# A change to a kernel

A Trainium2 kernel in raw Bass. Each change is traced through the code before it is run; then its result is given, and at the end why.

## The inputs

From the reference program:

~~~python
kernel_name = 'mk_adj_ffn_d4_adj_r2_d029d0'
~~~

The reference program's inputs, by name, type and shape:

~~~text
x: float32 [32, 256, 128]
adj: float32 [256, 256]
L0_gnn_W1: float32 [128, 128]
L0_gnn_b1: float32 [128]
L0_gnn_W2: float32 [128, 128]
L0_gnn_b2: float32 [128]
L0_ffn_gate_w: float32 [128, 8]
L0_ffn_gate_b: float32 [8]
L0_ffn_W1: float32 [8, 128, 256]
L0_ffn_b1: float32 [8, 256]
L0_ffn_W2: float32 [8, 256, 128]
L0_ffn_b2: float32 [8, 128]
L1_gnn_W1: float32 [256, 128]
L1_gnn_b1: float32 [256]
L1_gnn_g1: float32 [256]
L1_gnn_be1: float32 [256]
L1_gnn_W2: float32 [128, 256]
L1_gnn_b2: float32 [128]
L1_gnn_g2: float32 [128]
L1_gnn_be2: float32 [128]
L1_ffn_W_gat: float32 [128, 16]
L1_ffn_att_src: float32 [4, 4]
L1_ffn_att_dst: float32 [4, 4]
L1_ffn_b_gat: float32 [16]
L1_ffn_ln_gamma: float32 [16]
L1_ffn_ln_beta: float32 [16]
L1_ffn_W1: float32 [4, 128, 256]
L1_ffn_b1: float32 [4, 256]
L1_ffn_W2: float32 [4, 256, 128]
L1_ffn_b2: float32 [4, 128]
L1_ffn_edge_index: int32 [2, 524288]
L2_gnn_Wg0: float32 [128, 128]
L2_gnn_bg0: float32 [128]
L2_gnn_Wg1: float32 [128, 128]
L2_gnn_bg1: float32 [128]
L2_gnn_Wih: float32 [4, 512, 128]
L2_gnn_Whh: float32 [4, 512, 128]
L2_gnn_bih: float32 [4, 512]
L2_gnn_bhh: float32 [4, 512]
L2_ffn_router_w1: float32 [128, 64]
L2_ffn_router_b1: float32 [64]
L2_ffn_router_w2: float32 [64, 6]
L2_ffn_router_b2: float32 [6]
L2_ffn_expert_w1: float32 [6, 128, 128]
L2_ffn_expert_b1: float32 [6, 128]
L2_ffn_expert_w2: float32 [6, 128, 128]
L2_ffn_expert_b2: float32 [6, 128]
L2_ffn_expert_w3: float32 [6, 128, 128]
L2_ffn_expert_b3: float32 [6, 128]
L3_gnn_W_lin: float32 [128, 128]
L3_gnn_W_val: float32 [128, 128]
L3_gnn_a: float32 [4, 32]
L3_gnn_W_out: float32 [128, 128]
L3_gnn_src: int32 [256]
L3_gnn_dst: int32 [256]
L3_ffn_Wg: float32 [128, 8]
L3_ffn_bg: float32 [8]
L3_ffn_bias: float32 [8]
L3_ffn_W1: float32 [8, 128, 256]
L3_ffn_b1: float32 [8, 256]
L3_ffn_W2: float32 [8, 256, 128]
L3_ffn_b2: float32 [8, 128]
~~~

## The kernel

This version passes the check below. Parts that the changes do not touch are left out, as marked.

~~~python
from contextlib import ExitStack
import numpy as np
import concourse.bass as bass
from concourse import mybir
P = 128
B, N, D = 32, 256, 128
HALF = N // P
TOK = B * N
T = TOK // P
GRP = 4
NG = T // GRP
COLS = GRP * P
# ... lines 13 to 19 left out
AX = mybir.AxisListType
class Chain:
    def __init__(self, eng, sem, start=0):
        self.eng, self.sem, self.start, self.n = eng, sem, start, 0
    def __call__(self, ins, lag=0):
        self.free(ins)
        self.eng.wait_ge(self.sem, self.start + self.n - lag)
    def free(self, ins):
        self.n += 1
        ins.then_inc(self.sem, 1)
# ... lines 30 to 36 left out
    def sb(self, name, shape, dt=F32):
        return self.ctx.enter_context(self.nc.sbuf_tensor(f"{self.tag}_{name}", shape, dt))
# ... lines 39 to 42 left out
    def sems(self, *names):
        return [self.sem(n) for n in names]
# ... lines 45 to 50 left out
    g.ones = s.sb("ones", [P, P])
# ... lines 52 to 55 left out
    g.fidx = s.sb("fidx", [P, N])
# ... lines 57 to 82 left out
            def _(sp):
                src = x_in.rearrange("b (h p) d -> p (b h) d", p=P)
                sp.dma_start(g.x[:, 0:T // 2, :], src[:, 0:T // 2, :]).then_inc(loaded, 16)
                sp.dma_start(g.x[:, T // 2:T, :], src[:, T // 2:T, :]).then_inc(loaded, 16)
                sp.wait_ge(loaded, 32)
# ... lines 88 to 92 left out
            def _(sp):
                dst = out.rearrange("b (h p) d -> p (b h) d", p=P)
                sp.dma_start(dst[:, 0:T // 2, :], g.x[:, 0:T // 2, :]).then_inc(stored, 16)
                sp.dma_start(dst[:, T // 2:T, :], g.x[:, T // 2:T, :]).then_inc(stored, 16)
                sp.wait_ge(stored, 32)
# ... lines 98 to 106 left out
        ring = s.sb("ring", [P, 2, GRP, P]) if xn is None else None
        tp = s.ps("tp", [P, 2, COLS])
        stats_done, aggr_done, std_done, dve_step, norm_ready, dve_xn, act_xn, transposed, copied, loaded = s.sems(
            "stats_done", "aggr_done", "std_done", "dve_step", "norm_ready", "dve_xn", "act_xn", "transposed", "copied", "loaded")
# ... lines 111 to 115 left out
                def _(sp):
                    for dst, src in loads:
                        sp.dma_start(dst, src, allow_slow_non_contiguous=True).then_inc(loaded, 16)
                    sp.wait_ge(loaded, 16 * len(loads))
# ... lines 120 to 168 left out
    for sel, m, src in ((sel1, m1, l), (sel2, m2, tmp)):
# ... lines 170 to 187 left out
        rr = s.sb("rr", [P, T])
# ... lines 189 to 306 left out
        py = s.ps("py", [P, 2, GRP, P])
# ... lines 308 to 358 left out
    E, _, H = W1.shape
# ... lines 360 to 375 left out
            def _(sp):
                for dst, src in pairs:
                    sp.dma_start(dst, src, allow_slow_non_contiguous=True).then_inc(loaded, 16)
                sp.wait_ge(loaded, 16 * len(pairs))
# ... lines 380 to 385 left out
        py = s.ps("py", [P, 2, GRP, P])
# ... lines 387 to 450 left out
            def _(pe):
                for n, (dst, src) in enumerate(jobs):
                    if n >= 2:
                        pe.wait_ge(copied, n - 1)
                    q, p = dst.shape
                    nc.tensor.transpose(tp[0:q, n % 2, 0:p], src, g.ident[0:p, 0:p]).then_inc(turned, 1)
            @block.scalar
            def _(act):
                for n, (dst, src) in enumerate(jobs):
                    act.wait_ge(turned, n + 1)
                    q, p = dst.shape
                    nc.scalar.activation(dst, tp[0:q, n % 2, 0:p], ACT.Copy).then_inc(copied, 1)
# ... lines 463 to 478 left out
            def _(act):
                with act.Fori(0, NG // 4) as quad:
                    for j in range(4):
                        i = quad * 4 + j
                        act.wait_ge(summed, i + 1)
                        nc.scalar.activation(outT[:, bass.ds(quad * (4 * COLS) + j * COLS, COLS)], acc[:, j, :],
                                             func).then_inc(moved, 1)
def linear_T(nc, g, tag, ins, W, outs, func, bias):
    K, M = len(ins), len(outs)
    with Scope(nc, tag) as s:
# ... lines 489 to 491 left out
        with nc.Block() as block:
# ... lines 493 to 505 left out
            def _(act):
                with act.Fori(0, NG // per) as turn:
                    for j in range(per):
                        cols = bass.ds(turn * (per * COLS) + j * COLS, COLS)
                        for m in range(M):
                            act.wait_ge(done, turn * 4 + j * M + m + 1)
                            nc.scalar.activation(outs[m][:, cols], acc[:, j * M + m, :], func,
                                                 bias=bias[:, m:m + 1]).then_inc(moved, 1)
def to_tokens(nc, g, tag, inT, W, bias, dst, add=False):
# ... lines 515 to 561 left out
            def _(dve):
                for i in range(B // GRP):
                    dve.wait_ge(done, i + 1)
                    for nh in range(HALF):
                        dst = xv[:, bass.ts(i, GRP), nh, :]
                        last = nc.vector.tensor_tensor(dst, dst, acc[:, i % 2, nh, :, :], ALU.add)
                    last.then_inc(added, 1)
# ... lines 569 to 576 left out
        stats_done, aggr_done, std_done, dve_step, affine_ready, applied = s.sems(
            "stats_done", "aggr_done", "std_done", "dve_step", "affine_ready", "applied")
# ... lines 579 to 624 left out
        dve_step, deg_done, root_done, diag_done, row_done = s.sems("dve_step", "deg_done", "root_done", "diag_done", "row_done")
# ... lines 626 to 647 left out
            def _(act):
                act.wait_ge(deg_done, 1)
                nc.scalar.activation(dinv[:, :], dinv[:, :], ACT.Sqrt).then_inc(root_done, 1)
            @block.tensor
            def _(pe):
                pe.wait_ge(diag_done, HALF)
                for h in range(HALF):
                    last = nc.tensor.matmul(drow[:, bass.ts(h, P)], g.ones[:, :], tmp[:, h, 0:P], start=True, stop=True)
                last.then_inc(row_done, 1)
def lstm_skips(nc, g, tag, hT, WihT, WhhT, bias):
    MAXW = B * (N // 2)
    with Scope(nc, tag) as s:
# ... lines 660 to 665 left out
        gates_mm, gates_act, cell_done, tanh_done, state_done, dve_step = s.sems(
# ... lines 667 to 669 left out
        for p in range(1, 5):
            bb = {1: 2, 2: 4, 3: 4, 4: 8}[p]
# ... lines 672 to 675 left out
        for n, (p, st, b0, bb) in enumerate(work):
            start_of[(p, st, b0)] = n
        def view(buf, n):
            p, st, b0, bb = work[n]
            nw = N // p
            return buf[:, b0 * nw:(b0 + bb) * nw]
        def nodes(n, st):
            p, _, b0, bb = work[n]
# ... lines 684 to 687 left out
        def last_writer(n):
            p, st, b0, bb = work[n]
# ... lines 690 to 694 left out
        with nc.Block() as block:
# ... lines 696 to 712 left out
            def _(act):
                def tanh_cell(n):
                    act.wait_ge(cell_done, n + 1)
                    src = view(cst, n) if work[n][0] > 1 else wide(fc[:, n % 2, :], n)
                    nc.scalar.activation(wide(tc_[:, n % 2, :], n), src, ACT.Tanh).then_inc(tanh_done, 1)
                for n, (p, st, b0, bb) in enumerate(work):
# ... lines 719 to 721 left out
                    for k, f in enumerate((ACT.Sigmoid, ACT.Sigmoid, ACT.Tanh, ACT.Sigmoid)):
                        last = nc.scalar.activation(wide(gt[:, n % 2, k, :], n), wide(acc[:, n % 2, k, :], n), f,
                                                    bias=bias[:, p - 1, k:k + 1])
# ... lines 725 to 729 left out
            def _(dve):
                link = Chain(dve, dve_step)
                def cell(n):
                    p, st, b0, bb = work[n]
# ... lines 734 to 742 left out
                def state(n):
                    p, st, b0, bb = work[n]
# ... lines 745 to 759 left out
def sum_bias(nc, tag, a, b):
    with Scope(nc, tag) as s:
        summed = s.sem("summed")
        with nc.Block() as block:
            @block.vector
            def _(dve):
                nc.vector.tensor_tensor(a, a, b, ALU.add).then_inc(summed, 1)
def lstm_weights(nc, g, tag, Wih, Whh, bih, bhh, WihT, WhhT, bias):
    NP, G4, _ = Wih.shape
# ... lines 769 to 781 left out
HEADS, EXP = 4, 4
HE = HEADS * EXP
ROWS = HE + HEADS
SUB = 8
SHIFT_ROOM = 70.0
def leaky(nc, link, out, z, slope=0.2):
    link(nc.vector.scalar_tensor_tensor(out, z, slope, z, ALU.mult, ALU.max))
def gat_scores(nc, g, tag, xnT, W_gat, att_src, att_dst, b_gat, ln_g, ln_b, edges, scores):
    EDG = edges.shape[1]
    C = EDG // P
    LAST = TOK - 1
    TURN = 2 * SUB
# ... lines 794 to 797 left out
    with Scope(nc, tag) as s:
        rows = s.sb("rows", [P, T, ROWS])
# ... lines 800 to 806 left out
        with Scope(nc, tag + "n") as n:
# ... lines 808 to 815 left out
            (loaded, h_done, dve_step, top_done, topall_done, rows_done, stored, last_loaded, exp_in,
             exp_out) = n.sems("loaded", "h_done", "dve_step", "top_done", "topall_done", "rows_done", "stored",
                               "last_loaded", "exp_in", "exp_out")
            with nc.Block() as block:
                @block.sync
                def _(sp):
# ... lines 822 to 824 left out
                    sp.dma_start(table_s.rearrange("(t p) c -> p t c", p=P), rows[:, :, :]).then_inc(stored, 16)
# ... lines 826 to 829 left out
                def _(pe):
                    for t in range(T):
                        last = nc.tensor.matmul(ph[:, t, :], xnT[:, bass.ts(t, P)], W_gat, start=True, stop=True)
                    last.then_inc(h_done, 1)
                @block.gpsimd
                def _(pool):
                    pool.wait_ge(top_done, 1)
                    nc.gpsimd.partition_all_reduce(topall[:, :], top[:, :], P, bass.bass_isa.ReduceOp.max).then_inc(topall_done, 1)
# ... lines 838 to 869 left out
                def _(act):
                    for k, w in enumerate((wself, wlast)):
                        act.wait_ge(exp_in, k + 1)
                        nc.scalar.activation(w[:, :, :], w[:, :, :], ACT.Exp).then_inc(exp_out, 1)
        with Scope(nc, tag + "e") as e:
            src = e.sb("src", [P, C + TURN], I32)
# ... lines 876 to 881 left out
            with Scope(nc, tag + "k") as k:
# ... lines 883 to 885 left out
                loaded, dve_step, cnt_done, cntall_done = k.sems("loaded", "dve_step", "cnt_done", "cntall_done")
                with nc.Block() as block:
                    @block.sync
                    def _(sp):
                        sp.dma_start(src[:, 0:C], edges[0, :].rearrange("(p c) -> p c", p=P)).then_inc(loaded, 16)
                        sp.dma_start(dst[:, 0:C], edges[1, :].rearrange("(p c) -> p c", p=P)).then_inc(loaded, 16)
# ... lines 892 to 917 left out
                    def _(pool):
                        pool.wait_ge(cnt_done, 1)
                        nc.gpsimd.partition_all_reduce(cntall[:, :], cnt[:, :], P, bass.bass_isa.ReduceOp.max).then_inc(cntall_done, 1)
            with Scope(nc, tag + "p") as k:
# ... lines 922 to 927 left out
                (marks, dve_step, rep_done, zero_done, hot_ready, hot_used, hist_done) = k.sems(
                    "marks", "dve_step", "rep_done", "zero_done", "hot_ready", "hot_used", "hist_done")
                with nc.Block() as block:
                    @block.gpsimd
                    def _(pool):
                        nc.gpsimd.iota(rep[:, :, :], [[1, P], [0, TURN]], base=0, channel_multiplier=0,
                                       allow_small_or_imprecise_dtypes=True).then_inc(rep_done, 1)
                        nc.gpsimd.memset(zeros[:, :], 0.0).then_inc(zero_done, 1)
                    @block.vector
                    def _(dve):
                        kf = key[:, :].bitcast(F32)
                        pf = packed[:, :].bitcast(F32)
                        STEPS = 6
# ... lines 941 to 950 left out
                        with dve.Fori(0, C // (2 * TURN)) as i:
                            for j in range(2):
# ... lines 953 to 956 left out
                                nc.vector.tensor_tensor(ohh[:, j, :, :], rep[:, 0:T, :],
                                                        dhigh[:, cols].unsqueeze(1).to_broadcast([P, T, TURN]),
                                                        ALU.is_equal).then_inc(hot_ready, 1)
# ... lines 960 to 974 left out
            with Scope(nc, tag + "s") as k:
# ... lines 976 to 986 left out
                (marks, dve_step, split_done, idx_ready, exp_in, exp_out, hot_ready, hot_used,
                 sums_done, loop_step) = k.sems("marks", "dve_step", "split_done", "idx_ready", "exp_in", "exp_out",
                                                "hot_ready", "hot_used", "sums_done", "loop_step")
                gathered = k.sems("gathered0", "gathered1")
                load = lambda eng: eng.value_load(turns_i[0:1, 0:1], min_val=1, max_val=C // TURN)
                with nc.Block() as block:
                    @block.vector
                    def _(dve):
# ... lines 995 to 1008 left out
                        STEPS = 2 * (4 + 2 * SUB)
# ... lines 1010 to 1058 left out
                    def _(act):
                        turns = load(act)
                        with act.Fori(0, turns) as i:
                            for j in range(2):
                                act.wait_ge(exp_in, i * 2 + j + 1)
                                nc.scalar.activation(ex[:, j, :, :], ex[:, j, :, :], ACT.Exp).then_inc(exp_out, 1)
# ... lines 1065 to 1083 left out
        with Scope(nc, tag + "f") as f:
            num = f.sb("num", [P, T, HEADS, EXP])
            den = f.sb("den", [P, T, HEADS])
# ... lines 1087 to 1090 left out
            loaded, dve_step, root_in, root_out = f.sems("loaded", "dve_step", "root_in", "root_out")
            with nc.Block() as block:
                @block.sync
                def _(sp):
                    for k, src_v in enumerate((b_gat, ln_g, ln_b)):
                        sp.dma_start(vec[:, k, :], src_v.partition_broadcast(P)).then_inc(loaded, 16)
                @block.scalar
                def _(act):
                    act.wait_ge(root_in, 1)
                    nc.scalar.activation(v[:, :], v[:, :], ACT.Sqrt, bias=g.eps5[:, :], scale=1.0 / HE).then_inc(root_out, 1)
                @block.vector
                def _(dve):
                    link = Chain(dve, dve_step)
                    flat = lambda x: x[:, :, :, :].rearrange("p t h e -> p t (h e)")
# ... lines 1105 to 1128 left out
                    dve.sem_inc(root_in, 1)
                    dve.wait_ge(root_out, 1)
# ... lines 1131 to 1137 left out
def edge_attention(nc, g, tag, W_lin, W_val, a, W_out, src, dst):
# ... lines 1139 to 1141 left out
    with Scope(nc, tag) as s:
# ... lines 1143 to 1155 left out
        with Scope(nc, tag + "i") as k:
            pa = k.ps("pa", [P, EC, N])
            tmp = k.sb("tmp", [P, EC, N])
            loaded, zeroed, dve_step, hot_done, gathered, log_in, log_out, amat_loaded = k.sems(
                "loaded", "zeroed", "dve_step", "hot_done", "gathered", "log_in", "log_out", "amat_loaded")
            with nc.Block() as block:
# ... lines 1162 to 1194 left out
                def _(pe):
                    pe.wait_ge(hot_done, 1)
                    for c in range(EC):
                        for h in range(HALF):
                            last = nc.tensor.matmul(pa[:, c, :], hot_n[:, 0, h, bass.ts(c, P)], g.adj[:, h, :],
                                                    start=(h == 0), stop=(h == HALF - 1))
                    last.then_inc(gathered, 1)
                @block.scalar
                def _(act):
                    act.wait_ge(log_in, 1)
                    nc.scalar.activation(lg[:, :], lg[:, :], ACT.Ln, bias=eps8[:, :]).then_inc(log_out, 1)
# ... lines 1206 to 1217 left out
        with Scope(nc, tag + "m") as k:
# ... lines 1219 to 1229 left out
            (dve_step, leaky_done, dots_done, sc_done, turned, exp_in, exp_out, ex_turned, ex_copied, sum_done,
             loop_step) = k.sems("dve_step", "leaky_done", "dots_done", "sc_done", "turned", "exp_in", "exp_out",
                                 "ex_turned", "ex_copied", "sum_done", "loop_step")
            JT = 16
            with nc.Block() as block:
                @block.vector
                def _(dve):
# ... lines 1237 to 1248 left out
                    STEPS = JT + 1
# ... lines 1250 to 1270 left out
                def _(act):
                    act.wait_ge(exp_in, 1)
                    nc.scalar.activation(ex[:, :], ex[:, :], ACT.Exp).then_inc(exp_out, 1)
# ... lines 1274 to 1296 left out
LEVELS = 5
POINTS = 39
PASSES = 3
EPS = 2.0 ** -24
LARGE = 2.0 ** 50
def laplacian(nc, g, tag, Bm):
    with Scope(nc, tag) as s:
# ... lines 1304 to 1307 left out
        half = s.sb("half", [P, HALF])
        drow = s.ps("drow", [P, N])
        dve_step, deg_done, root_done, diag_done, row_done = s.sems("dve_step", "deg_done", "root_done", "diag_done", "row_done")
        with nc.Block() as block:
# ... lines 1312 to 1341 left out
            def _(act):
                act.wait_ge(deg_done, 1)
                nc.scalar.activation(dinv[:, :], dinv[:, :], ACT.Sqrt).then_inc(root_done, 1)
            @block.tensor
            def _(pe):
                pe.wait_ge(diag_done, HALF)
                for h in range(HALF):
                    last = nc.tensor.matmul(drow[:, bass.ts(h, P)], g.ones[:, :], tmp[:, h, 0:P], start=True, stop=True)
                last.then_inc(row_done, 1)
def tridiagonalise(nc, g, tag, Bm, As, VV):
    STRIP = 32
    with Scope(nc, tag) as s:
# ... lines 1354 to 1360 left out
        sq = s.sb("sq", [P, N])
# ... lines 1362 to 1375 left out
        (masks, zeroed, init, marks, dstep, x_ready, squared, root_done, v_ready, av_done, row_done) = s.sems(
            "masks", "zeroed", "init", "marks", "dstep", "x_ready", "squared", "root_done", "v_ready", "av_done", "row_done")
        columns = ((below, ALU.is_gt, 0), (sub, ALU.is_equal, -1), (eye, ALU.is_equal, 0))
        rows = ((stair, ALU.is_gt, 1 - N), (hot, ALU.is_equal, -N))
# ... lines 1380 to 1382 left out
        with nc.Block() as block:
# ... lines 1384 to 1417 left out
            def _(act):
                for first, end, hs, c0 in phases:
                    times = unroll(first, end)
                    with act.Fori(first // times, end // times) as turn:
                        for u in range(times):
# ... lines 1423 to 1429 left out
                            nc.scalar.activation(w["root"], w["n2"], ACT.Sqrt).then_inc(root_done, 1)
            @block.vector
            def _(dve):
# ... lines 1433 to 1456 left out
                for first, end, hs, c0 in phases:
                    STEPS = 21 + 3 * len(hs)
                    W = N - c0
                    h0 = hs[0]
                    base = count
                    times = unroll(first, end)
                    with dve.Fori(first // times, end // times) as turn:
                        for u in range(times):
# ... lines 1465 to 1467 left out
                            at, nxt = bass.ds(i, 1), bass.ds(i + 1, 1)
# ... lines 1469 to 1507 left out
def apply_reflections(nc, g, tag, VV, X):
    SQUARINGS = 7
    with Scope(nc, tag) as s:
        VT = s.sb("VT", [P, HALF, N])
        L = s.sb("L", [P, HALF, P])
# ... lines 1513 to 1515 left out
        G = s.sb("G", [P, HALF, P])
# ... lines 1517 to 1524 left out
        mm_done, dve_step, low_done, ready = s.sems("mm_done", "dve_step", "low_done", "ready")
        with nc.Block() as block:
            @block.gpsimd
            def _(pool):
                nc.gpsimd.affine_select(out=low[:, :], in_=g.ones[:, :], compare_op=ALU.is_gt, fill=0.0, base=0,
                                        pattern=[[-1, P]], channel_multiplier=1).then_inc(low_done, 1)
# ... lines 1531 to 1610 left out
def tridiagonal_rows(nc, g, tag, As, dL, eL):
    with Scope(nc, tag) as s:
# ... lines 1613 to 1615 left out
        masks, zeroed, picked, rows_done, dve_step = s.sems("masks", "zeroed", "picked", "rows_done", "dve_step")
        with nc.Block() as block:
            @block.gpsimd
            def _(pool):
                for k in range(2):
                    nc.gpsimd.affine_select(out=pick[:, k, :, :], in_=As[:, :, :], compare_op=ALU.is_equal, fill=0.0,
                                            base=-k, pattern=[[P, HALF], [-1, N]], channel_multiplier=1).then_inc(picked, 1)
            @block.tensor
            def _(pe):
                pe.wait_ge(picked, 2)
                for k in range(2):
                    for h in range(HALF):
                        last = nc.tensor.matmul(row[:, k, :], g.ones[:, :], pick[:, k, h, :], start=(h == 0), stop=(h == 1))
                last.then_inc(rows_done, 1)
# ... lines 1630 to 1646 left out
def eigenvalues(nc, g, tag, dL, eL, lam):
    F = HALF * POINTS
    INNER = 17
    with Scope(nc, tag) as s:
# ... lines 1651 to 1654 left out
        ne2 = s.sb("ne2", [P, N])
# ... lines 1656 to 1660 left out
        part = s.sb("part", [P, F])
# ... lines 1662 to 1671 left out
        dve_step, kk_done, sums_done, total_done = s.sems("dve_step", "kk_done", "sums_done", "total_done")
        with nc.Block() as block:
            @block.gpsimd
            def _(pool):
                nc.gpsimd.iota(kk[:, :], [[0, HALF], [1, POINTS]], base=1, channel_multiplier=0,
                               allow_small_or_imprecise_dtypes=True).then_inc(kk_done, 1)
                nc.gpsimd.iota(kk0[:, :], [[1, F]], base=1, channel_multiplier=F,
                               allow_small_or_imprecise_dtypes=True).then_inc(kk_done, 1)
            @block.tensor
            def _(pe):
                pe.wait_ge(sums_done, 1)
                nc.tensor.matmul(total[:, :], g.ones[:, :], sums[:, :], start=True, stop=True).then_inc(total_done, 1)
            @block.vector
            def _(dve):
# ... lines 1686 to 1700 left out
                STEPS = 4 * INNER - 2 + 11
                TURNS = (N - 1) // INNER
                for turn in range(PASSES):
# ... lines 1704 to 1713 left out
                    base = link.n
                    with dve.Fori(0, TURNS) as j:
# ... lines 1716 to 1733 left out
                        inner.free(tt(cnt[:, :], cnt[:, :], part[:, :], ALU.add))
                        inner(nc.vector.tensor_copy(pos[:, 0, :], pos[:, INNER, :]))
                        assert inner.n == STEPS, inner.n
                    link.n = base + STEPS * TURNS
                    if turn == 0:
                        for k in range(0, N, J):
                            wide = [P, J, F]
                            link(tt(below[:, :, :], cnt[:, :].unsqueeze(1).to_broadcast(wide),
                                    g.fidx[:, k:k + J].unsqueeze(2).to_broadcast(wide), ALU.is_le))
                            link(nc.vector.tensor_reduce(sums[:, k:k + J], below[:, :, :], AX.X, ALU.add))
                        dve.sem_inc(sums_done, 1)
                        dve.wait_ge(total_done, 1)
                        for c in range(HALF):
                            part_c = diag[:, bass.ts(c, P)]
                            link(tt(part_c, total[:, bass.ts(c, P)], g.ident[:, :], ALU.mult))
                            link(nc.vector.tensor_reduce(up[:, c:c + 1], part_c, AX.X, ALU.add))
                    else:
                        by_c = cnt[:, :].rearrange("p (c k) -> p c k", c=HALF)
                        link(tt(by_c, by_c, g.pidx[:, :].unsqueeze(2).to_broadcast(per_c), ALU.is_le))
                        link(nc.vector.tensor_reduce(up[:, :], by_c, AX.X, ALU.add))
                    link(stt(lo[:, :], up[:, :], h[:, :], lo[:, :], ALU.mult, ALU.add))
                link(stt(lam[:, :], h[:, :].to_broadcast([P, HALF]), 0.5, lo[:, :], ALU.mult, ALU.add))
def eigenvectors(nc, g, tag, dL, eL, lam, V):
    L5 = LEVELS
# ... lines 1758 to 1771 stand in the diff
        m = s.sb("m", [P, HALF])
        co = s.sb("co", [P, L5, HALF, N])
        za = s.sb("za", [P, L5, HALF, N])
# ... lines 1775 to 1780 stand in the diff
        top = s.sb("top", [P, 1])
        limit = s.sb("limit", [P, 1])
        big = s.sb("big", [P, HALF])
        sg = s.sb("sg", [P, HALF])
        here = s.sb("here", [P, HALF])
# ... lines 1786 to 1916 stand in the diff
                link(tt(gam[:, :, :], gam[:, :, :], hot[:, :, :], ALU.subtract))
                link(stt(gam[:, :, :], gam[:, :, :], -1.0, gam[:, :, :], ALU.mult, ALU.max))
                link(nc.vector.tensor_reduce(m[:, :], gam[:, :, :], AX.X, ALU.min))
                wide = [P, HALF, N]
                link(ts(rev[:, :], g.fidx[:, :], -1.0, float(N), ALU.mult, ALU.add))
                link(tt(hot[:, :, :], gam[:, :, :], m[:, :].unsqueeze(2).to_broadcast(wide), ALU.is_equal))
# ... lines 1923 to 1944 stand in the diff
                z = za
                link(ts(z[:, :, :, :], z[:, :, :, :], 1e15, -1e15, ALU.min, ALU.max))
                link(tt(zb[:, :, :, :], z[:, :, :, :], z[:, :, :, :], ALU.mult))
                nc.vector.tensor_reduce(rn[:, :, :], zb[:, :, :, :], AX.X, ALU.add).then_inc(norm_in, 1)
                dve.wait_ge(norm_out, 1)
                link(nc.vector.reciprocal(rn[:, :, :], rn[:, :, :]))
                link(ts(sg[:, :], z[:, 0, :, 0], 0.0, 2.0, ALU.is_ge, ALU.mult))
                link(ts(sg[:, :], sg[:, :], -1.0, parity[:, :], ALU.add, ALU.mult))
                dve.wait_ge(top_out, 1)
                link(ts(limit[:, :], psum_top[:, :], 1.0, 8 * EPS / 2 ** 0.5, ALU.add, ALU.mult))
                for L in range(L5 - 2, -1, -1):
                    size = N >> L
                    tears = 1 << L
                    left, right = slice(size // 2 - 1, N, size), slice(size // 2, N, size)
                    e = eL[:, L, left]
                    many = [P, HALF, tears]
                    a, b = w1[:, :, 0:tears], w2[:, :, 0:tears]
                    link(stt(ae[:, 0:tears], e, -1.0, e, ALU.mult, ALU.max))
                    link(tt(a, z[:, L + 1, :, left], z[:, L + 1, :, right], ALU.add))
                    link(tt(a, a, ae[:, 0:tears].unsqueeze(1).to_broadcast(many), ALU.mult))
                    link(nc.vector.tensor_reduce(big[:, :], a, AX.X, ALU.add))
                    link(stt(big[:, :], big[:, :], -1.0, big[:, :], ALU.mult, ALU.max))
                    link(tt(big[:, :], big[:, :], rn[:, L + 1, :], ALU.mult))
# ... lines 1968 to 1981 left out
def back_and_refine(nc, g, tag, Bm, VV, V, U, UT):
    with Scope(nc, tag) as s:
        X = s.sb("X", [P, HALF, N])
# ... lines 1985 to 1999 left out
        mm_done, copied, dve_step = s.sems("mm_done", "copied", "dve_step")
# ... lines 2001 to 2065 left out
def laplacian_vectors(nc, g, tag, U, UT):
    with Scope(nc, tag) as s:
# ... lines 2068 to 2070 left out
        dL = s.sb("dL", [P, LEVELS, N])
        eL = s.sb("eL", [P, LEVELS, N])
        lam = s.sb("lam", [P, HALF])
# ... lines 2074 to 2235 left out
~~~

## The check

Each version is built for the chip and then run in the instruction-level simulator with its race detector on. The run must end, and the outputs must be finite and agree with the reference within bounds. A version can fail by a data race, a semaphore race, a deadlock, NaN or inf, wrong values, a read of memory that it has not written, or a refusal by the build. The simulator fills memory that was never written with NaN and refuses most reads of bytes that still belong to an earlier tile.

## Change 1, to the kernel above

~~~diff
--- before.py
+++ after.py
@@ -1758,14 +1758,13 @@
     BLK = N >> (LEVELS - 1)
     PAIRS = BLK - 1
     SWEEPS = N // BLK
-    ALL = [P, N + 1, 2, L5, HALF]
+    ALL = [P, N, 2, L5, HALF]
     with Scope(nc, tag) as s:
         q = s.sb("q", ALL)
-        ne2 = s.sb("ne2", [P, N + 1, 2, L5])
-        INNER = BLK
-        ring = s.sb("ring", [P, INNER + 1, 2, L5, HALF])
-        win = s.sb("win", [P, INNER, 2, L5])
-        rq = s.sb("rq", [P, 2, L5, HALF])
+        rq = s.sb("rq", ALL)
+        ne2 = s.sb("ne2", [P, N, 2, L5])
+        step = s.sb("step", [P, 2, L5, HALF])
+        nl = s.sb("nl", [P, HALF])
         gam = s.sb("gam", [P, HALF, N])
         hot = s.sb("hot", [P, HALF, N])
         rev = s.sb("rev", [P, N])
@@ -1775,6 +1774,7 @@
         zb = s.sb("zb", [P, L5, HALF, N])
         rn = s.sb("rn", [P, L5, HALF])
         ae = s.sb("ae", [P, N])
+        sqe = s.sb("sqe", [P, 2, N])
         se = s.sb("se", [P, N])
         w1 = s.sb("w1", [P, HALF, 8])
         w2 = s.sb("w2", [P, HALF, 8])
@@ -1786,131 +1786,178 @@
         psum_top = s.ps("psum_top", [P, 1])
         parity = s.sb("parity", [P, 1])
         dq = s.sb("dq", [P, BLK])
-        eq = s.sb("eq", [P, PAIRS])
+        eq = s.sb("eq", [P, PAIRS, 2])
         keep = s.sb("keep", [P, PAIRS])
         last = s.sb("last", [P, PAIRS])
         picks = s.sb("picks", [P, 3, PAIRS])
         pk = s.sb("pk", [P, 3])
-        names = ["l", "rte", "sig0", "root", "sign", "den", "sig", "gam0", "gam1", "p", "c", "s0", "s1", "r", "ri", "t", "u", "ci", "ci2", "hit"]
+        wide_w = s.sb("wide_w", [P, BLK])
+        G = s.sb("G", [P, BLK])
+        rr = s.sb("rr", [P, BLK, 2])
+        ri = s.sb("ri", [P, PAIRS, 2])
+        sn = s.sb("sn", [P, PAIRS])
+        dn = s.sb("dn", [P, PAIRS])
+        names = ["l", "rte", "root", "half", "sig0", "sq0", "rti", "sign", "den", "nsig", "p", "num", "z", "rp", "hit"]
         row = s.sb("row", [P, len(names)])
         v = {n: row[:, k:k + 1] for k, n in enumerate(names)}
-        dve_step, top_in, top_out, root_in, root_out, norm_in, norm_out = s.sems(
-            "dve_step", "top_in", "top_out", "root_in", "root_out", "norm_in", "norm_out")
-        with nc.Block() as block:
+        (dve_step, pivot_step, squares, ne2_set, nl_set, filled, top_in, top_out, rte_in, rte_out, root_in, root_out, norm_in,
+         norm_out) = s.sems("dve_step", "pivot_step", "squares", "ne2_set", "nl_set", "filled", "top_in", "top_out", "rte_in",
+                            "rte_out", "root_in", "root_out", "norm_in", "norm_out")
+        with nc.Block() as block:
+            @block.gpsimd
+            def _(pool):
+                for L in range(L5):
+                    if L >= 2:
+                        pool.wait_ge(ne2_set, 2 * (L - 1))
+                    a = sqe[:, L % 2, :]
+                    nc.gpsimd.tensor_tensor(a, eL[:, L, :], eL[:, L, :], ALU.mult).then_inc(squares, 1)
+                    pool.wait_ge(squares, 2 * L + 1)
+                    nc.gpsimd.tensor_scalar(a, a, -1.0, -1e-30, ALU.mult, ALU.min).then_inc(squares, 1)
+                    pool.wait_ge(squares, 2 * L + 2)
+                    nc.gpsimd.tensor_scalar(ne2[:, 1:N, 0, L], sqe[:, L % 2, 0:N - 1], LARGE * LARGE, None, ALU.mult).then_inc(ne2_set, 1)
+                    nc.gpsimd.tensor_scalar(ne2[:, 0:N, 1, L], sqe[:, L % 2, ::-1], LARGE * LARGE, None, ALU.mult).then_inc(ne2_set, 1)
             @block.tensor
             def _(pe):
                 pe.wait_ge(top_in, 1)
                 nc.tensor.matmul(psum_top[:, :], g.ones[:, :], top[:, :], start=True, stop=True).then_inc(top_out, 1)
             @block.scalar
             def _(act):
-                with act.Fori(0, SWEEPS) as k:
-                    act.wait_ge(root_in, k * 2 + 1)
-                    nc.scalar.activation(v["rte"], v["rte"], ACT.Sqrt).then_inc(root_out, 1)
-                    act.wait_ge(root_in, k * 2 + 2)
-                    nc.scalar.activation(v["root"], v["root"], ACT.Sqrt).then_inc(root_out, 1)
+                def roots(k):
+                    act.wait_ge(rte_in, k + 1)
+                    nc.scalar.activation(v["rte"], v["rte"], ACT.Sqrt).then_inc(rte_out, 1)
+                    act.wait_ge(root_in, k + 1)
+                    nc.scalar.activation(v["root"], v["sq0"], ACT.Sqrt, bias=g.ones[:, 0:1]).then_inc(root_out, 1)
+                act.wait_ge(nl_set, 1)
+                for L in range(L5):
+                    for c in range(HALF):
+                        for a, d in enumerate((dL[:, L, :], dL[:, L, ::-1])):
+                            nc.scalar.activation(q[:, :, a, L, c], d, ACT.Identity, scale=LARGE, bias=nl[:, c:c + 1]).then_inc(filled, 1)
+                for k in range(SWEEPS):
+                    roots(k)
                 act.wait_ge(norm_in, 1)
                 nc.scalar.activation(rn[:, :, :], rn[:, :, :], ACT.Sqrt).then_inc(norm_out, 1)
             @block.vector
             def _(dve):
                 tt, ts, stt = nc.vector.tensor_tensor, nc.vector.tensor_scalar, nc.vector.scalar_tensor_tensor
                 link = Chain(dve, dve_step)
+                ts(nl[:, :], lam[:, :], -LARGE, None, ALU.mult).then_inc(nl_set, 1)
                 tt(top[:, :], lam[:, 1:2], g.ident[:, P - 1:P], ALU.mult).then_inc(top_in, 1)
-                link(nc.vector.memset(q[:, N, :, :, :], 1.0))
-                link(nc.vector.memset(ne2[:, N, :, :], -1.0))
-                link(nc.vector.memset(ne2[:, 0, 0, :], -1.0))
-                for L in range(L5):
-                    for c in range(HALF):
-                        link(ts(q[:, 0:N, 0, L, c], dL[:, L, :], lam[:, c:c + 1], LARGE, ALU.subtract, ALU.mult))
-                        link(ts(q[:, 0:N, 1, L, c], dL[:, L, ::-1], lam[:, c:c + 1], LARGE, ALU.subtract, ALU.mult))
-                    link(stt(ae[:, :], eL[:, L, :], -1.0, eL[:, L, :], ALU.mult, ALU.mult))
-                    link(ts(ae[:, :], ae[:, :], -1e-30, LARGE * LARGE, ALU.min, ALU.mult))
-                    link(nc.vector.tensor_copy(ne2[:, 1:N, 0, L], ae[:, 0:N - 1]))
-                    link(nc.vector.tensor_copy(ne2[:, 0:N, 1, L], ae[:, ::-1]))
-                link(stt(q[:, 0, :, :, :], q[:, 0, :, :, :], 0.0, q[:, 0, :, :, :], ALU.is_equal, ALU.add))
-                link(nc.vector.tensor_copy(ring[:, 0, :, :, :], q[:, 0, :, :, :]))
+                def pivots(r, part):
+                    if r == 0 and part == 0:
+                        dve.wait_ge(filled, 2 * L5 * HALF)
+                        dve.wait_ge(ne2_set, 2 * L5)
+                        stt(q[:, 0, :, :, :], q[:, 0, :, :, :], 0.0, q[:, 0, :, :, :], ALU.is_equal, ALU.add).then_inc(pivot_step, 1)
+                    dve.wait_ge(pivot_step, 4 * r + part + 1)
+                    if part == 0:
+                        nc.vector.reciprocal(rq[:, r, :, :, :], q[:, r, :, :, :]).then_inc(pivot_step, 1)
+                    elif r == N - 1:
+                        return
+                    elif part == 1:
+                        tt(step[:, :, :, :], rq[:, r, :, :, :], ne2[:, r + 1, :, :].unsqueeze(3).to_broadcast([P, 2, L5, HALF]),
+                           ALU.mult).then_inc(pivot_step, 1)
+                    elif part == 2:
+                        tt(q[:, r + 1, :, :, :], q[:, r + 1, :, :, :], step[:, :, :, :], ALU.add).then_inc(pivot_step, 1)
+                    else:
+                        nxt = q[:, r + 1, :, :, :]
+                        stt(nxt, nxt, 0.0, nxt, ALU.is_equal, ALU.add).then_inc(pivot_step, 1)
                 e = eL[:, LEVELS - 1, 0:PAIRS]
-                link(ts(dq[:, :], dL[:, LEVELS - 1, 0:BLK], 1.0, None, ALU.add))
-                link(tt(eq[:, :], e, e, ALU.mult))
+                link(nc.vector.memset(eq[:, :, :], 0.0))
+                link.free(ts(dq[:, :], dL[:, LEVELS - 1, 0:BLK], 1.0, None, ALU.add))
+                link.free(tt(eq[:, :, 0], e, e, ALU.mult))
                 link(nc.vector.memset(parity[:, :], 1.0))
-                base = link.n
-                PRE, PER = 26, 17
-                STEPS = 2 + PRE + PER * PAIRS - 1 + 3 + 5
-                with dve.Fori(0, SWEEPS) as k:
-                    link = Chain(dve, dve_step, k * STEPS + base)
-                    rows = bass.ds(k * INNER + 1, INNER)
-                    link.free(ts(ring[:, 1:INNER + 1, :, :, :].rearrange("p n a l c -> p (n a l c)"),
-                                 q[:, rows, :, :, :].rearrange("p n a l c -> p (n a l c)"), 1.0, None, ALU.mult))
-                    link(ts(win[:, :, :, :].rearrange("p n a l -> p (n a l)"),
-                            ne2[:, rows, :, :].rearrange("p n a l -> p (n a l)"), 1.0, None, ALU.mult))
-                    link(tt(keep[:, :], dq[:, 0:PAIRS], dq[:, 1:BLK], ALU.mult))
-                    link(stt(keep[:, :], keep[:, :], -1.0, keep[:, :], ALU.mult, ALU.max))
-                    link(stt(keep[:, :], keep[:, :], EPS * EPS, eq[:, :], ALU.mult, ALU.is_lt))
-                    link(tt(eq[:, :], eq[:, :], keep[:, :], ALU.mult))
-                    link(tt(last[:, :], keep[:, :], g.fidx[:, 1:BLK], ALU.mult))
-                    link(nc.vector.tensor_reduce(v["l"], last[:, :], AX.X, ALU.max))
+                r = 0
+                for k in range(SWEEPS):
+                    def between(n):
+                        if k > 0:
+                            pivots(r + n // 4, n % 4)
+                    sq = eq[:, :, 0]
+                    link.free(tt(keep[:, :], dq[:, 0:PAIRS], dq[:, 1:BLK], ALU.mult))
+                    between(0)
+                    dve.wait_ge(dve_step, link.n)
+                    link.free(stt(keep[:, :], keep[:, :], -1.0, keep[:, :], ALU.mult, ALU.max))
+                    between(1)
+                    dve.wait_ge(dve_step, link.n)
+                    link.free(stt(keep[:, :], keep[:, :], EPS * EPS, sq, ALU.mult, ALU.is_lt))
+                    between(2)
+                    dve.wait_ge(dve_step, link.n)
+                    link.free(tt(last[:, :], keep[:, :], g.fidx[:, 1:BLK], ALU.mult))
+                    link.free(tt(sq, sq, keep[:, :], ALU.mult))
+                    dve.wait_ge(dve_step, link.n - 1)
+                    link.free(nc.vector.tensor_reduce(v["l"], last[:, :], AX.X, ALU.max))
+                    between(3)
+                    dve.wait_ge(dve_step, link.n)
                     link(ts(last[:, :], g.fidx[:, 1:BLK], v["l"], None, ALU.is_equal))
-                    for j, src in enumerate((eq[:, :], dq[:, 0:PAIRS], dq[:, 1:BLK])):
-                        link(tt(picks[:, j, :], src, last[:, :], ALU.mult))
-                    link(nc.vector.tensor_reduce(pk[:, :], picks[:, :, :], AX.X, ALU.add))
-                    ts(v["rte"], pk[:, 0:1], 1e-36, None, ALU.max).then_inc(root_in, 1)
-                    dve.wait_ge(root_out, k * 2 + 1)
-                    link(nc.vector.reciprocal(v["ri"], v["rte"]))
-                    link(ts(v["sig0"], pk[:, 1:2], pk[:, 2:3], 0.5, ALU.subtract, ALU.mult))
-                    link(tt(v["sig0"], v["sig0"], v["ri"], ALU.mult))
-                    link(tt(v["root"], v["sig0"], v["sig0"], ALU.mult))
-                    ts(v["root"], v["root"], 1.0, None, ALU.add).then_inc(root_in, 1)
+                    for j, src in enumerate((sq, dq[:, 0:PAIRS], dq[:, 1:BLK])):
+                        link.free(tt(picks[:, j, :], src, last[:, :], ALU.mult))
+                    dve.wait_ge(dve_step, link.n)
+                    link.free(nc.vector.tensor_reduce(pk[:, :], picks[:, :, :], AX.X, ALU.add))
+                    between(4)
+                    dve.wait_ge(dve_step, link.n)
+                    ts(v["rte"], pk[:, 0:1], 1e-36, None, ALU.max).then_inc(rte_in, 1)
+                    link.free(ts(v["half"], pk[:, 1:2], pk[:, 2:3], 0.5, ALU.subtract, ALU.mult))
+                    between(5)
+                    dve.wait_ge(rte_out, k + 1)
+                    link(nc.vector.reciprocal(v["rti"], v["rte"]))
+                    link.free(tt(v["sig0"], v["half"], v["rti"], ALU.mult))
+                    between(6)
+                    dve.wait_ge(dve_step, link.n)
+                    tt(v["sq0"], v["sig0"], v["sig0"], ALU.mult).then_inc(root_in, 1)
                     link(ts(v["sign"], v["sig0"], 0.0, 2.0, ALU.is_ge, ALU.mult))
-                    dve.wait_ge(root_out, k * 2 + 2)
-                    link(stt(v["den"], v["sign"], -1.0, v["root"], ALU.add, ALU.mult))
-                    link(tt(v["den"], v["den"], v["sig0"], ALU.add))
+                    link.free(ts(v["sign"], v["sign"], -1.0, None, ALU.add))
+                    between(7)
+                    dve.wait_ge(dve_step, link.n)
+                    dve.wait_ge(root_out, k + 1)
+                    link(stt(v["den"], v["root"], v["sign"], v["sig0"], ALU.mult, ALU.add))
                     link(nc.vector.reciprocal(v["den"], v["den"]))
-                    link(tt(v["den"], v["den"], v["rte"], ALU.mult))
-                    link(tt(v["sig"], pk[:, 2:3], v["den"], ALU.subtract))
-                    link(tt(v["gam0"], dq[:, 0:1], v["sig"], ALU.subtract))
-                    link(stt(v["hit"], v["gam0"], 0.0, keep[:, 0:1], ALU.is_gt, ALU.mult))
-                    link(ts(v["hit"], v["hit"], -2.0, 1.0, ALU.mult, ALU.add))
-                    link(tt(parity[:, :], parity[:, :], v["hit"], ALU.mult))
-                    link(tt(v["p"], v["gam0"], v["gam0"], ALU.mult))
+                    link(stt(v["nsig"], v["den"], v["rte"], pk[:, 2:3], ALU.mult, ALU.subtract))
+                    link(ts(wide_w[:, :], dq[:, :], v["nsig"], None, ALU.add))
+                    link.free(tt(v["p"], wide_w[:, 0:1], wide_w[:, 0:1], ALU.mult))
+                    link.free(tt(v["z"], eq[:, 0, 0:1], wide_w[:, 0:1], ALU.mult))
+                    link.free(nc.vector.tensor_copy(G[:, 0:1], wide_w[:, 0:1]))
+                    link.free(stt(v["hit"], wide_w[:, 0:1], 0.0, keep[:, 0:1], ALU.is_gt, ALU.mult))
+                    if k > 0:
+                        r += 2
                     for i in range(PAIRS):
-                        bb, g0, g1 = eq[:, i:i + 1], v[f"gam{i % 2}"], v[f"gam{(i + 1) % 2}"]
-                        sn, sn_old = v[f"s{i % 2}"], v[f"s{(i + 1) % 2}"]
-                        link.free(ts(v["r"], v["p"], bb, 1e-37, ALU.add, ALU.add))
-                        link(nc.vector.reciprocal(rq[:, :, :, :], ring[:, i, :, :, :]), lag=1)
-                        link.free(nc.vector.reciprocal(v["ri"], v["r"]))
-                        if i > 0:
-                            link.free(tt(eq[:, i - 1:i], sn_old, v["r"], ALU.mult))
-                        dve.wait_ge(link.sem, link.start + link.n - (2 if i > 0 else 1))
-                        link(tt(rq[:, :, :, :], rq[:, :, :, :],
-                                win[:, i, :, :].unsqueeze(3).to_broadcast([P, 2, L5, HALF]), ALU.mult), lag=2 if i > 0 else 1)
-                        link.free(stt(v["c"], v["p"], 1e-37, v["ri"], ALU.add, ALU.mult))
-                        link(tt(sn, bb, v["ri"], ALU.mult), lag=2)
-                        link(tt(ring[:, i + 1, :, :, :], ring[:, i + 1, :, :, :], rq[:, :, :, :], ALU.add), lag=2)
-                        link(ts(v["ci"], v["c"], 1e-30, None, ALU.max), lag=1)
-                        pivot = ring[:, i + 1, :, :, :]
-                        link(stt(pivot, pivot, 0.0, pivot, ALU.is_equal, ALU.add), lag=3)
-                        link.free(tt(v["t"], sn, g0, ALU.mult))
-                        link(ts(v["u"], dq[:, i + 1:i + 2], v["sig"], v["c"], ALU.subtract, ALU.mult), lag=3)
-                        link(nc.vector.reciprocal(v["ci2"], v["ci"]), lag=1)
-                        link.free(tt(g1, v["u"], v["t"], ALU.subtract))
-                        link(stt(dq[:, i:i + 1], dq[:, i + 1:i + 2], g0, v["t"], ALU.add, ALU.add), lag=1)
-                        link(stt(v["p"], g1, g1, v["ci2"], ALU.mult, ALU.mult), lag=1)
-                        link(tt(dq[:, i:i + 1], dq[:, i:i + 1], v["u"], ALU.subtract), lag=1)
-                    link(nc.vector.reciprocal(rq[:, :, :, :], ring[:, PAIRS, :, :, :]))
-                    link(tt(eq[:, PAIRS - 1:PAIRS], v[f"s{(PAIRS - 1) % 2}"], v["p"], ALU.mult))
-                    link(tt(rq[:, :, :, :], rq[:, :, :, :],
-                            win[:, PAIRS, :, :].unsqueeze(3).to_broadcast([P, 2, L5, HALF]), ALU.mult))
-                    link(tt(dq[:, PAIRS:BLK], v["sig"], v[f"gam{PAIRS % 2}"], ALU.add))
-                    link(tt(ring[:, INNER, :, :, :], ring[:, INNER, :, :, :], rq[:, :, :, :], ALU.add))
-                    pivot = ring[:, INNER, :, :, :]
-                    link(stt(pivot, pivot, 0.0, pivot, ALU.is_equal, ALU.add))
-                    link(ts(q[:, rows, :, :, :].rearrange("p n a l c -> p (n a l c)"),
-                            ring[:, 1:INNER + 1, :, :, :].rearrange("p n a l c -> p (n a l c)"), 1.0, None, ALU.mult))
-                    link(nc.vector.tensor_copy(ring[:, 0, :, :, :], ring[:, INNER, :, :, :]))
-                    assert link.n == STEPS, (link.n, STEPS)
-                link = Chain(dve, dve_step)
-                link.n = base + STEPS * SWEEPS
-                flat = q[:, 0:N, :, :, :].rearrange("p n a l c -> p (n a l c)")
-                link(ts(flat, flat, 1e37, -1e37, ALU.min, ALU.max))
+                        more = r < N and (k > 0 or i >= 6)
+                        dve.wait_ge(dve_step, link.n)
+                        link.free(ts(rr[:, i, :], eq[:, i, :], v["p"], 1e-37, ALU.add, ALU.add))
+                        if more:
+                            pivots(r, 0)
+                        dve.wait_ge(dve_step, link.n)
+                        link.free(nc.vector.reciprocal(ri[:, i, :], rr[:, i, :]))
+                        link.free(stt(v["num"], wide_w[:, i + 1:i + 2], rr[:, i, 1:2], v["z"], ALU.mult, ALU.subtract))
+                        if more:
+                            pivots(r, 1)
+                        if i == 0:
+                            link.free(ts(v["hit"], v["hit"], -2.0, 1.0, ALU.mult, ALU.add))
+                        dve.wait_ge(dve_step, link.n)
+                        link.free(tt(G[:, i + 1:i + 2], v["num"], ri[:, i, 0:1], ALU.mult))
+                        link.free(ts(v["rp"], ri[:, i, 1:2], rr[:, i, 0:1], 1e30, ALU.mult, ALU.min))
+                        if more:
+                            pivots(r, 2)
+                        if i == 0:
+                            link.free(tt(parity[:, :], parity[:, :], v["hit"], ALU.mult))
+                        dve.wait_ge(dve_step, link.n)
+                        p_out = v["p"] if i + 1 < PAIRS else rr[:, PAIRS, 0:1]
+                        link.free(stt(p_out, G[:, i + 1:i + 2], G[:, i + 1:i + 2], v["rp"], ALU.mult, ALU.mult))
+                        if i + 1 < PAIRS:
+                            link.free(tt(v["z"], eq[:, i + 1, 0:1], G[:, i + 1:i + 2], ALU.mult))
+                        if more:
+                            pivots(r, 3)
+                            r += 1
+                    link.free(tt(sn[:, :], sq, ri[:, :, 0], ALU.mult))
+                    link.free(tt(dn[:, :], dq[:, 1:BLK], G[:, 0:PAIRS], ALU.add))
+                    dve.wait_ge(dve_step, link.n)
+                    link.free(tt(sq, sn[:, :], rr[:, 1:BLK, 0], ALU.mult))
+                    link.free(tt(dq[:, 0:PAIRS], dn[:, :], G[:, 1:BLK], ALU.subtract))
+                    link(tt(dq[:, PAIRS:BLK], G[:, PAIRS:BLK], v["nsig"], ALU.subtract))
+                while r < N:
+                    for part in range(4):
+                        pivots(r, part)
+                    r += 1
+                dve.wait_ge(pivot_step, 4 * (N - 1) + 2)
+                ends = q[:, :, :, 0, :]
+                link(ts(ends, ends, 1e37, -1e37, ALU.min, ALU.max))
                 for c in range(HALF):
                     link(tt(gam[:, c, :], q[:, 0:N, 0, 0, c], q[:, N - 1::-1, 1, 0, c], ALU.add))
                     link(ts(hot[:, c, :], dL[:, 0, :], lam[:, c:c + 1], LARGE, ALU.subtract, ALU.mult))
@@ -1923,22 +1970,14 @@
                 link(tt(hot[:, :, :], hot[:, :, :], rev[:, :].unsqueeze(1).to_broadcast(wide), ALU.mult))
                 link(nc.vector.tensor_reduce(m[:, :], hot[:, :, :], AX.X, ALU.max))
                 link(tt(hot[:, :, :], rev[:, :].unsqueeze(1).to_broadcast(wide), m[:, :].unsqueeze(2).to_broadcast(wide), ALU.is_equal))
-                flat2 = ne2[:, 0:N, :, :].rearrange("p n a l -> p (n a l)")
-                half = N * L5
-                for part in range(4):
-                    piece = flat[:, bass.ts(part, half)]
-                    tiny = flat2[:, 0:half]
-                    link(ts(tiny, piece, 0.0, 1e-30, ALU.is_equal, ALU.mult))
-                    link(tt(piece, piece, tiny, ALU.add))
-                link(nc.vector.reciprocal(flat, flat))
                 link(nc.vector.memset(co[:, :, :, 0], 0.0))
                 for L in range(L5):
                     for c in range(HALF):
-                        link(stt(co[:, L, c, 1:N], eL[:, L, 0:N - 1], -LARGE, q[:, N - 2::-1, 1, L, c], ALU.mult, ALU.mult))
+                        link(stt(co[:, L, c, 1:N], eL[:, L, 0:N - 1], -LARGE, rq[:, N - 2::-1, 1, L, c], ALU.mult, ALU.mult))
                         link(nc.vector.tensor_tensor_scan(za[:, L, c, :], co[:, L, c, :], hot[:, c, :], 0.0, ALU.mult, ALU.add))
                 for L in range(L5):
                     for c in range(HALF):
-                        link(stt(co[:, L, c, :], eL[:, L, ::-1], -LARGE, q[:, N - 1::-1, 0, L, c], ALU.mult, ALU.mult))
+                        link(stt(co[:, L, c, :], eL[:, L, ::-1], -LARGE, rq[:, N - 1::-1, 0, L, c], ALU.mult, ALU.mult))
                         link(nc.vector.tensor_tensor_scan(zb[:, L, c, :], co[:, L, c, :], hot[:, c, ::-1], 0.0, ALU.mult, ALU.add))
                         link(tt(za[:, L, c, :], za[:, L, c, :], zb[:, L, c, ::-1], ALU.add))
                         link(tt(za[:, L, c, :], za[:, L, c, :], hot[:, c, :], ALU.subtract))
~~~

### Trace

1. Inventory, in diff order.
- Buffers: `q` loses its row N; `ring`, `win` and the small `rq` go. New are a full-size `rq` ([P, 256, 2, 5, 2], 20480 bytes a partition), `step`, `nl`, `sqe` and small rows; `eq` gains a last axis of 2.
- Semaphores: `pivot_step`, `squares`, `ne2_set`, `nl_set`, `filled`, `rte_in`, `rte_out` are new; `root_in` and `root_out` are now counted once per sweep.
- GpSimd fills `ne2`, ScalarE fills `q`, and the VectorE sweep is unrolled in Python, with pivot parts interleaved through `pivots(r, part)`.
- Tail: only level 0 of `q` is clamped; `co` reads `rq` instead of an inverted `q`.

2. GpSimd fill. At L=0, `squares` goes 1, 2, with `pool.wait_ge(squares, 2 * L + 1)` and `2 * L + 2` after each write of `sqe[:, 0]`. Two reads then raise `ne2_set` to 2. At L=2, slot 0 is rewritten after `pool.wait_ge(ne2_set, 2 * (L - 1))` = 2, which is the two reads of L=0. At L=4 the wait is 6. The value -e², capped at -1e-30, times LARGE², matches the removed lines. All operands are SBUF, so GpSimd may take them. Does anything read `ne2[:, 0, 0, :]`, no longer written? The only read is `ne2[:, r + 1, :, :]` with r at least 0, so row 0 is never read.

3. ScalarE fill. `nl` is written with `.then_inc(nl_set, 1)` and read after `act.wait_ge(nl_set, 1)`. There are 5·2·2 = 20 activations, and `dve.wait_ge(filled, 2 * L5 * HALF)` waits for 20. The Trainium skill's ScalarE page gives scale and bias as one fused multiply-add with a single rounding. LARGE is a power of two, so LARGE·d − LARGE·lam equals the old (d − lam)·LARGE. The fills do not wait on the sweep, so no cycle arises here.

4. Root handshakes. At sweep k, VectorE raises `rte_in` to k+1, and ScalarE answers `rte_out` k+1; then `root_in` and `root_out` do the same. Both sides count sixteen. `sq0` is read by ScalarE before `root_out`, and its next write comes a sweep later, so that buffer is ordered.

5. Sweep scalars. `keep`, `last`, `picks` and `pk` each have a `dve.wait_ge(dve_step, link.n)` before their consumer. The one looser wait, `link.n - 1`, covers the write of `last` and leaves only the `sq` product open; the next wait closes that before `picks` reads `sq`. `den`, `nsig` and `wide_w` use full links.
In the pair loop, `rr` waits for `p`; `ri` and `num` wait for `rr`; `G` and `rp` wait for `ri` and `num`; and `p_out` waits for `G` and `rp`. `eq[:, i, 1]` comes from the memset at the start. `rr[:, 1:BLK, 0]` is complete, since `p_out` at i=14 is `rr[:, PAIRS, 0:1]` with a full wait after it. `dq[:, 0:PAIRS]` is rewritten after the wait that covers `dn`. No unordered pair appears.

6. Pivot chain, first trip. Can `pivots` run before its inputs exist? At k=0, `more` needs i ≥ 6, so row 0 starts at i=6. It waits for `filled` and `ne2_set`, then the zero fix raises `pivot_step` to 1. Part 0 waits 1 and raises to 2; part 1 waits 2, raises to 3; part 2 waits 3, raises to 4; part 3 waits 4, raises to 5. Row 1 part 0 waits 4+0+1 = 5. A middle row, r=100, starts at 401 and part 0 waits 401. The chain is exact for every row that runs all four parts, and `step` and `q[:, r + 1]` are each covered.

7. Row count. At k=0 the trips i=6..14 do rows 0 to 8, so r=9. Each later sweep does two rows through `between(0)` to `between(7)`, then `r += 2`, then up to fifteen rows in the pair loop: 17 per sweep. After k=14, r = 9 + 14·17 = 247. At k=15, `between` does rows 247 and 248, and r becomes 249. The pair trips i=0..6 then do rows 249 to 255, with `more` true at i=6 since 255 < 256. The last row is thus handled inside the pair loop with all four calls.

8. Last row, r = N − 1 = 255. Does its early return skip the waits as well as the work? The order of the body is:
`dve.wait_ge(pivot_step, 4 * r + part + 1)`
`if part == 0:` reciprocal, `.then_inc(pivot_step, 1)`
`elif r == N - 1:` `return`
The wait stands before the return. The semaphore holds 1 + 4·255 = 1021 when row 255 starts. Part 0 waits for 1021 and raises it to 1022. Part 1 waits for 1022, which is met, and returns with no instruction. Part 2 waits for 4·255 + 2 + 1 = 1023. Only `pivots` increments `pivot_step`, part 1 added nothing, and any later increment would have to come from VectorE, which sits at this wait. The value stays at 1022. The later `dve.wait_ge(pivot_step, 4 * (N - 1) + 2)` = 1022 confirms that total. VectorE stops at i=6 of the last sweep.

9. Does anything else rescue it? The trailing `while r < N` loop has the same calls but is never reached, and would emit nothing as r already passed 255 in Python. ScalarE then waits for `norm_in`, which only VectorE raises, so it stops too.

10. Remaining places. `rq` row 255 is written by part 0 before the stop. `co` reads `rq` rows 0 to 255 behind the later `pivot_step` wait, which covers all their writes. The added SBUF is about 20 KiB of `rq` plus small rows against `ring` and `win` removed; the visible tiles come to roughly 95 KiB, and the enclosing scopes are left out, so the full sum cannot be formed. `root` takes `bias=g.ones[:, 0:1]`, a per-partition SBUF pointer, which ScalarE accepts.

11. Weighing. The ordering in the fills and sweeps closes, and no earlier unwritten read was found. The wait for 1023 against a maximum of 1022 does not depend on the schedule. The forecast is a hang of VectorE in the last sweep, with ScalarE waiting behind it, before any output of this function is produced.

Verdict before the run: it deadlocks (chance of passing: 3 in 100).

### Result

The version deadlocked.

~~~text
DeadlockException: Deadlock detected!
simulate(): machine quiescent with 6 timeline(s) still parked — deadlock:
  The program has branches, so an instruction said to be still to come may never run.
  Core 0: DVE is stuck at I-11328 (EventSemaphore, just before kernel.py:1942): l0g_vec_pivot_step (Sem132) is 1022 and must be >= 1023. Everything found on this core that adds to it has run; DVE I-11319 (Reciprocal, kernel.py:1852) is the last in program order.
  Core 0: PL is stuck at I-11745 (EventSemaphore, just after kernel.py:1818): barrier_Pool_Activation_PE_DVE_SP_gather (Sem96) is 2 and must be >= 4. ACT I-11736 (Drain, just before kernel.py:462) would add 1, but comes 2 instructions after I-5895, where ACT is stuck; 265 more instructions would add to it.
  Core 0: PE is stuck at I-11739 (EventSemaphore, just before kernel.py:456): barrier_Pool_Activation_PE_DVE_SP_release (Sem97) is 0 and must be >= 1. PL I-11746 (EventSemaphore) would add 4, but comes 1 instruction after I-11745, where PL is stuck; 66 more instructions would add to it.
  Core 0: SP is stuck at I-11743 (EventSemaphore): barrier_Pool_Activation_PE_DVE_SP_release (Sem97) is 0 and must be >= 1. PL I-11746 (EventSemaphore) would add 4, but comes 1 instruction after I-11745, where PL is stuck; 66 more instructions would add to it.
  Core 0: ACT is stuck at I-5895 (Activation, kernel.py:1838): l0g_vec_norm_in (Sem143) is 0 and must be >= 1. DVE I-11579 (TensorReduce, kernel.py:1987) would add 1, but comes 141 instructions after I-11328, where DVE is stuck.
~~~

## Trying a fix

Step 8 found this fault: DVE parked at `l0g_vec_pivot_step` 1022 of 1023 is its part 2 of row 255; the ACT, PL, PE and SP waits follow from it. The repair must return before the wait, keeping the total 1022 that the later wait expects.

~~~diff
--- before.py
+++ after.py
@@ -1848,9 +1848,9 @@
                         dve.wait_ge(ne2_set, 2 * L5)
                         stt(q[:, 0, :, :, :], q[:, 0, :, :, :], 0.0, q[:, 0, :, :, :], ALU.is_equal, ALU.add).then_inc(pivot_step, 1)
+                    if r == N - 1 and part > 0:
+                        return
                     dve.wait_ge(pivot_step, 4 * r + part + 1)
                     if part == 0:
                         nc.vector.reciprocal(rq[:, r, :, :, :], q[:, r, :, :, :]).then_inc(pivot_step, 1)
-                    elif r == N - 1:
-                        return
                     elif part == 1:
                         tt(step[:, :, :, :], rq[:, r, :, :, :], ne2[:, r + 1, :, :].unsqueeze(3).to_broadcast([P, 2, L5, HALF]),
~~~

Row 255 now emits only the wait for 1021 and the reciprocal that raises `pivot_step` to 1022. Parts 1 to 3 emit nothing, and the wait for `4 * (N - 1) + 2` still orders the tail behind that reciprocal. Earlier rows keep every wait, and no buffer grows. The remaining risk is a race or value fault in the tail that the hang hid; recounting the sweeps and the fills showed none. Chance of passing: 92 in 100.

The patched version passed the check.

The run confirms that the 1022 increments meet every remaining wait on `pivot_step`, and that the tail behind it passes the race and value checks. The patched version was not run on a chip. The patch cures the fault: it removes only waits that guarded no instruction of row 255, so it gives up neither an overlap nor a part of the change. No other printed place has the slip.

## Why change 1 failed

A wait needs enough increments: its target may not exceed what the code issues ahead of it together with what other engines can still issue. That comes from the code and the message. Before the change, VectorE's waits on its own steps in the sweep were counted by `Chain`, whose `n` rises only with an instruction that increments, so a skipped part could not raise a target. `4 * r + part + 1` counts parts, skipped ones too. A chip would hang too (not run): the Trainium skill's hang page lists unsatisfiable semaphore waits as a cause.

The trace in hindsight. Step 8 decided it, and step 7's row count, which places row 255 at i=6 of the last sweep, holds. Step 9's ScalarE waiting for `norm_in` is confirmed by the message.

Step 10 is off in one sum: "roughly 95 KiB" recounts to 92488 bytes, about 90 KiB, for the tiles printed. Its enclosing scopes are left out, but the space doubt is settled, since the version was built and simulated. No second fault was named. The closures in steps 2 to 6 agree with the patched version's pass.

To carry over. When a chain of semaphore-counted parts skips one that would increment, compare the target of every wait that is still issued with the increments really issued by then or still to come from other engines. Where they fall short, put the skip ahead of the wait or lower the target.
